# A change to a kernel

A Trainium2 kernel in Tile. Each change is traced through the code before it is run; then its result is given, and at the end why.

## The inputs

The reference program's inputs, by name, type and shape:

~~~text
x: float32 [16, 1024, 32, 32]
L0_conv_w_conv1: float32 [256, 1024]
L0_conv_bn1_s: float32 [256]
L0_conv_bn1_b: float32 [256]
L0_conv_wq: float32 [256, 256]
L0_conv_bnq_s: float32 [256]
L0_conv_bnq_b: float32 [256]
L0_conv_wk: float32 [256, 256]
L0_conv_bnk_s: float32 [256]
L0_conv_bnk_b: float32 [256]
L0_conv_wv: float32 [256, 256]
L0_conv_bnv_s: float32 [256]
L0_conv_bnv_b: float32 [256]
L0_conv_pos_h: float32 [256, 3, 1]
L0_conv_pos_w: float32 [256, 1, 3]
L0_conv_bnatt_s: float32 [256]
L0_conv_bnatt_b: float32 [256]
L0_conv_w_conv3: float32 [1024, 256]
L0_conv_bn3_s: float32 [1024]
L0_conv_bn3_b: float32 [1024]
L1_conv_w1: float32 [256, 1024, 1, 1]
L1_conv_w2: float32 [256, 256, 3, 3]
L1_conv_w3: float32 [1024, 256, 1, 1]
L1_conv_g1: float32 [256]
L1_conv_b1: float32 [256]
L1_conv_m1: float32 [256]
L1_conv_v1: float32 [256]
L1_conv_g2: float32 [256]
L1_conv_b2: float32 [256]
L1_conv_m2: float32 [256]
L1_conv_v2: float32 [256]
L1_conv_g3: float32 [1024]
L1_conv_b3: float32 [1024]
L1_conv_m3: float32 [1024]
L1_conv_v3: float32 [1024]
~~~

## The kernel

This version passes the check below.

~~~python
from contextlib import ExitStack
import concourse.bass as bass
import concourse.tile as tile
from concourse import mybir
from concourse._compat import with_exitstack
from concourse.ap import AP
F32 = mybir.dt.float32
AF = mybir.ActivationFunctionType
ALU = mybir.AluOpType
AX = mybir.AxisListType
P = 128
B, C, H, W = 16, 1024, 32, 32
HW = H * W
WID = 256
NC = C // P
NW = WID // P
HALF = HW // 2
HROWS = H // 2
KK = 9
HEAD_DIM = 8
EPS = 1e-5
RELU = AF.Relu
AHEAD = 4
CHUNKS = 12
EARLY = CHUNKS - 8
NJ = 4
JROWS = H // NJ
JPIX = JROWS * W
PW = W + 2
HALO = (JROWS + 2) * PW
NPOS = 4
G = P // HEAD_DIM
NH = NW * G
NU = 4
NT = H // 2
TILES = NT * NT
_PARAMS = [
    ("L0_conv_bn1_s", NW), ("L0_conv_bn1_b", NW),
    ("L0_conv_bnq_s", NW), ("L0_conv_bnq_b", NW),
    ("L0_conv_bnk_s", NW), ("L0_conv_bnk_b", NW),
    ("L0_conv_bnv_s", NW), ("L0_conv_bnv_b", NW),
    ("L0_conv_bnatt_s", NW), ("L0_conv_bnatt_b", NW),
    ("L0_conv_bn3_s", NC), ("L0_conv_bn3_b", NC),
    ("L1_conv_g1", NW), ("L1_conv_g2", NW), ("L1_conv_g3", NC),
    ("L1_conv_b1", NW), ("L1_conv_b2", NW), ("L1_conv_b3", NC),
    ("L1_conv_m1", NW), ("L1_conv_m2", NW), ("L1_conv_m3", NC),
    ("L1_conv_v1", NW), ("L1_conv_v2", NW), ("L1_conv_v3", NC),
    ("L0_conv_pos_h", 3 * NW), ("L0_conv_pos_w", 3 * NW),
]
_COL = {}
_NPAR = 0
for _n, _k in _PARAMS:
    _COL[_n] = _NPAR
    _NPAR += _k
_NBN = NW + NW + NC
@with_exitstack
def sa_bottleneck_kernel(ctx: ExitStack, tc: tile.TileContext, x, w1t, wqkvt, w3t, u1t, u2t, u3t, params, out):
    nc = tc.nc
    ctx.enter_context(tc.manual_schedule())
    const = ctx.enter_context(tc.tile_pool(name="const", bufs=1))
    wpool = ctx.enter_context(tc.tile_pool(name="wpool", bufs=3))
    xpool = ctx.enter_context(tc.tile_pool(name="xpool", bufs=CHUNKS))
    hpool = ctx.enter_context(tc.tile_pool(name="hpool", bufs=3))
    apool = ctx.enter_context(tc.tile_pool(name="apool", bufs=1))
    ppool = ctx.enter_context(tc.tile_pool(name="ppool", bufs=4))
    zpool = ctx.enter_context(tc.tile_pool(name="zpool", bufs=1))
    psum = ctx.enter_context(tc.tile_pool(name="psum", bufs=4, space=bass.MemoryType.PSUM))
    dram = ctx.enter_context(tc.tile_pool(name="dram", bufs=1, space=bass.MemoryType.DRAM))
    xs, xr = {}, {}
    def load_x(b, c):
        if b < B:
            t = xpool.tile([P, HW], F32, tag="x", name=f"x_{b}_{c}")
            (nc.scalar if b < AHEAD else nc.gpsimd).dma_start(t, x[b, c * P : (c + 1) * P, :])
            xs[b, c] = t
    def load_residual(b, c):
        if b < B:
            t = xpool.tile([P, HW], F32, tag="x", name=f"r_{b}_{c}")
            nc.gpsimd.dma_start(t, x[b, c * P : (c + 1) * P, :])
            xr[b, c] = t
    par = const.tile([P, _NPAR], F32, tag="par", name="par")
    nc.scalar.dma_start(par, params)
    uw = dram.tile([NU, P, NW, NU, WID], F32, tag="uw", name="uw")
    ws = dram.tile([2, P, NW, C], F32, tag="ws", name="ws")
    queue, ready = [], []
    def fetch(name, b):
        t = wpool.tile([P, 2048], F32, tag="w", name=f"{name}_{b}")
        if name[0] == "U":
            i = int(name[1])
            nc.sync.dma_start(t, uw[i].rearrange("p m j o -> p (m j o)"))
            ready.append((name, b, t.rearrange("p (m j o) -> p m j o", m=NW, j=NU)))
            return
        if name in ("w3", "u3"):
            nc.sync.dma_start(t, ws[name == "u3"].rearrange("p n o -> p (n o)"))
            ready.append((name, b, t.rearrange("p (n o) -> p n o", n=NW)))
            return
        src, n = {"w1": (w1t, WID), "wqkv": (wqkvt, 3 * WID), "u1": (u1t, WID)}[name]
        chunks = src.shape[0] // P
        view = t[:, : chunks * n].rearrange("p (c n) -> p c n", n=n)
        src = src.rearrange("(c p) n -> p c n", p=P)
        if b == 0 and name == "w1":
            for c in range(chunks):
                nc.sync.dma_start(view[:, c], src[:, c])
        else:
            nc.sync.dma_start(view, src)
        ready.append((name, b, view))
    def more_weights():
        if queue:
            fetch(*queue.pop(0))
    def take(name, b):
        at, of, t = ready.pop(0)
        assert (at, of) == (name, b), (at, of, name, b)
        return t
    def col(name, j, n=1):
        return par[:, _COL[name] + j : _COL[name] + j + n]
    def bn_block(name):
        return par[:, _COL[name] : _COL[name] + _NBN]
    bn_inv = const.tile([P, _NBN], F32, tag="bn_inv", name="bn_inv")
    bn_sh = const.tile([P, _NBN], F32, tag="bn_sh", name="bn_sh")
    bn_a = const.tile([P, _NBN], F32, tag="bn_a", name="bn_a")
    bn_r = const.tile([P, _NBN], F32, tag="bn_r", name="bn_r")
    bn_t = const.tile([P, _NBN], F32, tag="bn_t", name="bn_t")
    nc.vector.tensor_scalar(bn_a, bn_block("L1_conv_v1"), EPS, None, ALU.add)
    nc.scalar.activation(bn_r, bn_a, AF.Sqrt)
    nc.vector.reciprocal(bn_t, bn_r)
    nc.vector.tensor_mul(bn_t, bn_t, bn_a)
    nc.vector.tensor_add(bn_t, bn_t, bn_r)
    nc.vector.tensor_scalar(bn_t, bn_t, 0.5, None, ALU.mult)
    nc.vector.reciprocal(bn_r, bn_t)
    nc.vector.tensor_mul(bn_inv, bn_r, bn_block("L1_conv_g1"))
    nc.vector.tensor_mul(bn_t, bn_inv, bn_block("L1_conv_m1"))
    nc.vector.tensor_sub(bn_sh, bn_block("L1_conv_b1"), bn_t)
    members = const.tile([P, G], F32, tag="members", name="members")
    nc.gpsimd.memset(members, 1.0)
    for base, sign in ((0, 1), (HEAD_DIM - 1, -1)):
        nc.gpsimd.affine_select(
            out=members,
            in_=members,
            compare_op=ALU.is_ge,
            fill=0.0,
            base=base,
            pattern=[[-sign * HEAD_DIM, G]],
            channel_multiplier=sign,
        )
    offsets = const.tile([P, NW, NPOS], F32, tag="offsets", name="offsets")
    pos = const.tile([P, NW, G, NPOS], F32, tag="pos", name="pos")
    for n in range(NW):
        for half, name in enumerate(("L0_conv_pos_h", "L0_conv_pos_w")):
            nc.vector.tensor_tensor(
                offsets[:, n, 2 * half : 2 * half + 2],
                col(name, 3 * n, 2),
                col(name, 3 * n + 2).to_broadcast([P, 2]),
                ALU.subtract,
            )
        nc.vector.tensor_tensor(
            pos[:, n],
            members.unsqueeze(2).to_broadcast([P, G, NPOS]),
            offsets[:, n].unsqueeze(1).to_broadcast([P, G, NPOS]),
            ALU.mult,
        )
    ones = const.tile([P, P], F32, tag="ones", name="ones")
    nc.gpsimd.memset(ones, 1.0)
    eye = const.tile([P, P], F32, tag="eye", name="eye")
    nc.gpsimd.affine_select(
        out=eye, in_=ones, compare_op=ALU.is_equal, fill=0.0, base=0, pattern=[[-1, P]], channel_multiplier=1
    )
    def temporary(name):
        return ppool.tile([P, 2 * HW], F32, tag="t", name=name)
    def scaled_weights():
        scales = (col("L0_conv_bn3_s", 0, NC), bn_inv[:, 2 * NW : 2 * NW + NC])
        diags, scaled = [], []
        for scale in scales:
            diag = temporary("diag")[:, :C]
            nc.vector.tensor_tensor(
                diag.rearrange("p (o m) -> p o m", m=P),
                eye.unsqueeze(1).to_broadcast([P, NC, P]),
                scale.unsqueeze(2).to_broadcast([P, NC, P]),
                ALU.mult,
            )
            diags.append(diag)
        for src in (w3t, u3t):
            t = temporary("scaled").rearrange("p (n o) -> p n o", n=NW)
            nc.sync.dma_start(t, src.rearrange("(n p) o -> p n o", p=P))
            scaled.append(t)
        yield
        for which in range(2):
            row = psum.tile([P, C], F32, tag="ps", name="row")
            for half in range(2):
                nc.tensor.matmul(
                    row[:, halves(half)], ones, diags[which][:, halves(half)], start=True, stop=True
                )
            for n in range(NW):
                t = scaled[which][:, n, :]
                nc.vector.tensor_tensor(t, t, row, ALU.mult)
            nc.sync.dma_start(ws[which], scaled[which])
    def winograd_weights():
        n = 3 * WID
        for m in range(NW):
            first, second, third, fourth = (temporary("g") for _ in range(4))
            g = first[:, :n], first[:, n : 2 * n], second[:, :n]
            mid = second[:, n : 2 * n], third[:, :n]
            s, t = third[:, n : 2 * n], fourth[:, :n]
            def spread(g, dst, n):
                nc.vector.tensor_add(s[:, :n], g[0], g[2])
                nc.vector.tensor_scalar(t[:, :n], g[1], 0.5, None, ALU.mult)
                for to, op in zip(dst, (ALU.add, ALU.subtract)):
                    nc.vector.scalar_tensor_tensor(to, s[:, :n], 0.5, t[:, :n], ALU.mult, op)
            for i in range(3):
                nc.sync.dma_start(g[i], u2t[m * P : (m + 1) * P, i * n : (i + 1) * n])
            spread(g, mid, n)
            for i, row in enumerate((g[0], mid[0], mid[1], g[2])):
                u = xpool.tile([P, HW], F32, tag="x", name="u").rearrange("p (j o) -> p j o", j=NU)
                row = row.rearrange("p (j o) -> p j o", j=3)
                spread([row[:, j, :] for j in range(3)], (u[:, 1, :], u[:, 2, :]), WID)
                nc.vector.tensor_copy(u[:, 0, :], row[:, 0, :])
                nc.vector.tensor_copy(u[:, 3, :], row[:, 2, :])
                nc.sync.dma_start(uw[i][:, m], u)
    pads = []
    for name in ("kp", "vh"):
        t = const.tile([P, NW, H + 2, PW], F32, tag=name, name=name)
        nc.gpsimd.memset(t, 0.0)
        pads.append(t)
    kp, vh = pads
    def inside(t, n):
        return t[:, n, 1 : 1 + H, 1 : 1 + W]
    def rows(ap):
        return ap.rearrange("p (r w) -> p r w", w=W)
    def halves(half):
        return slice(half * HALF, (half + 1) * HALF)
    def reduce_conv(chunk, wt, evict, done=True):
        ps = [psum.tile([P, HW], F32, tag="ps", name="ps") for _ in range(NW)]
        for c in range(NC):
            src = chunk(c)
            for n in range(NW):
                for half in range(2):
                    nc.tensor.matmul(
                        ps[n][:, halves(half)],
                        wt[:, c, n * P : (n + 1) * P],
                        src[:, halves(half)],
                        start=(c == 0),
                        stop=(c == NC - 1),
                    )
            if c == NC - 1:
                for n in range(NW):
                    evict(n, ps[n])
                if done:
                    more_weights()
            yield c
    class Expand:
        def __init__(self, b, shift):
            self.b, self.shift, self.ahead = b, shift, []
        def seed(self):
            ps = psum.tile([P, HW], F32, tag="ps", name="ps")
            nc.scalar.activation(ps, xr[self.b, len(self.ahead)], AF.Identity)
            self.ahead.append(ps)
        def chunks(self, wt, src, then):
            for o in range(NC):
                ps = self.ahead[o]
                for half in range(2):
                    for n in range(NW):
                        nc.tensor.matmul(
                            ps[:, halves(half)],
                            wt[:, n, o * P : (o + 1) * P],
                            src[:, n, halves(half)],
                            start=False,
                            stop=(n == NW - 1),
                            skip_group_check=True,
                        )
                (self.seed if o + 2 < NC else then)()
                nc.scalar.activation(xr[self.b, o], ps, RELU, bias=self.shift(o), scale=1.0)
                if o == NC - 1:
                    more_weights()
                yield o
    def nothing():
        pass
    def first_conv(b, w1, done=True):
        h = hpool.tile([P, NW, HW], F32, tag="h", name=f"h_{b}")
        def evict(n, ps):
            nc.scalar.activation(
                h[:, n, :], ps, RELU, bias=col("L0_conv_bn1_b", n), scale=col("L0_conv_bn1_s", n)
            )
        hidden[b] = h
        yield from reduce_conv(lambda c: xs.pop((b, c)), w1, evict, done)
    hidden, projected, attended = {}, {}, {}
    def by_quarter(name, width, per):
        t = dram.tile([NJ, NW, P * per // HEAD_DIM, width], F32, tag=name, name=name)
        return t.rearrange("j n c w -> n c j w"), t.rearrange("j n (g d) w -> (j n g) (d w)", d=per)
    def project(b, wqkv, done=True):
        h = hidden.pop(b)
        def conv(which, n):
            ps = psum.tile([P, HW], F32, tag="ps", name="ps")
            at = which * WID + n * P
            for half in range(2):
                for m in range(NW):
                    nc.tensor.matmul(
                        ps[:, halves(half)],
                        wqkv[:, m, at : at + P],
                        h[:, m, halves(half)],
                        start=(m == 0),
                        stop=(m == NW - 1),
                    )
            return ps
        def norm(dst, src, name, n, func):
            nc.scalar.activation(
                dst, src, func,
                bias=col(f"L0_conv_{name}_b", n), scale=col(f"L0_conv_{name}_s", n),
            )
        def halo(name, which, func, pad):
            t = apool.tile([P, HEAD_DIM, HALO], F32, tag=name, name=f"{name}_{b}")
            moved[name] = t.rearrange("p d (r w) -> p d r w", w=PW)
            room, back = by_quarter(name, HALO, HEAD_DIM)
            for n in range(NW):
                norm(inside(pad, n), rows(conv(which, n)), name, n, func)
                block = pad[:, n]
                nc.sync.dma_start(
                    room[n], AP(block.tensor, block.offset, [block.ap[0], [JROWS * PW, NJ], [1, HALO]])
                )
                if n == NW - 1:
                    nc.gpsimd.dma_start(t.rearrange("p d w -> p (d w)"), back)
                yield name, n
        moved = projected[b] = {}
        yield from halo("bnk", 1, RELU, kp)
        q = ppool.tile([P, NW, HW], F32, tag="t", name=f"q_{b}")
        moved["q"] = apool.tile([P, HEAD_DIM, JPIX], F32, tag="qc", name=f"qc_{b}")
        room, back = by_quarter("q", JPIX, HEAD_DIM)
        for n in range(NW):
            norm(q[:, n, :], conv(0, n), "bnq", n, RELU)
            nc.sync.dma_start(room[n], q[:, n, :].rearrange("p (j w) -> p j w", j=NJ))
            if n == NW - 1:
                nc.gpsimd.dma_start(moved["q"].rearrange("p d w -> p (d w)"), back)
            yield "q", n
        for at in halo("bnv", 2, AF.Identity, vh):
            if at[1] == 0:
                ps = psum.tile([P, HW], F32, tag="ps", name="ps")
                for half in range(2):
                    for n in range(NW):
                        nc.tensor.matmul(
                            ps[n * G * NPOS : (n + 1) * G * NPOS, halves(half)],
                            pos[:, n].rearrange("p g t -> p (g t)"),
                            q[:, n, halves(half)],
                            start=True,
                            stop=True,
                        )
                by_offset = ppool.tile([P, 2 * HW], F32, tag="t", name="by_offset")[:, :HW]
                nc.scalar.activation(by_offset, ps, AF.Identity)
                pc = apool.tile([P, NPOS, JPIX], F32, tag="pc", name=f"pc_{b}")
                room, back = by_quarter("pos", JPIX, NPOS)
                by_offset = by_offset.rearrange("p (j w) -> p j w", j=NJ)
                for n in range(NW):
                    nc.sync.dma_start(room[n], by_offset[n * G * NPOS : (n + 1) * G * NPOS])
                nc.gpsimd.dma_start(pc.rearrange("p t w -> p (t w)"), back)
                moved["pos"] = pc
            elif done:
                more_weights()
            yield at
    def by_row(t):
        return t.rearrange("p d (r w) -> p d r w", w=W)
    def logits(b):
        qc, kc, pc = (projected[b][name] for name in ("q", "bnk", "pos"))
        e = apool.tile([P, KK, JPIX], F32, tag="e", name=f"e_{b}")
        for k in range(KK):
            i, j = divmod(k, 3)
            t = ppool.tile([P, HEAD_DIM, JPIX], F32, tag="t", name="prod")
            nc.vector.tensor_tensor(
                by_row(t), by_row(qc), kc[:, :, i : i + JROWS, j : j + W], ALU.mult
            )
            yield 2.3
            nc.vector.tensor_add(t[:, 0:4], t[:, 0:4], t[:, 4:8])
            nc.vector.tensor_add(t[:, 0:2], t[:, 0:2], t[:, 2:4])
            nc.vector.tensor_add(e[:, k, :], t[:, 0], t[:, 1])
            yield 2.4
        by_tap = e.rearrange("p (i j) n -> p i j n", i=3)
        shape = [P, 2, 3, JPIX]
        part = by_tap[:, 0:2]
        nc.vector.tensor_tensor(part, part, pc[:, 0:2].unsqueeze(2).to_broadcast(shape), ALU.add)
        shape = [P, 3, 2, JPIX]
        part = by_tap[:, :, 0:2]
        nc.vector.tensor_tensor(part, part, pc[:, 2:4].unsqueeze(1).to_broadcast(shape), ALU.add)
        yield 3.5
        def tree(op, dst):
            t = ppool.tile([P, 2 * HW], F32, tag="t", name="tree")[:, :HW]
            t = t.rearrange("p (k n) -> p k n", k=4)
            nc.vector.tensor_tensor(t, e[:, 0:4, :], e[:, 4:8, :], op)
            nc.vector.tensor_tensor(t[:, 0:2, :], t[:, 0:2, :], t[:, 2:4, :], op)
            nc.vector.tensor_tensor(dst, t[:, 0, :], t[:, 1, :], op)
            nc.vector.tensor_tensor(dst, dst, e[:, 8, :], op)
        mx = apool.tile([P, JPIX], F32, tag="mx", name="mx")
        tree(ALU.max, mx)
        yield 2.7
        nc.vector.tensor_tensor(e, e, mx.unsqueeze(1).to_broadcast([P, KK, JPIX]), ALU.subtract)
        yield 2.6
        yield None
        nc.scalar.activation(e, e, AF.Exp)
        yield 3.0
        se = apool.tile([P, JPIX], F32, tag="mx", name="se")
        tree(ALU.add, se)
        nc.vector.reciprocal(se, se)
        yield 3.9
        weights_of[b] = e, se
    weights_of = {}
    def weighted(b):
        e, se = weights_of.pop(b)
        vc = projected.pop(b)["bnv"]
        acc = ppool.tile([P, HEAD_DIM, JPIX], F32, tag="t", name="acc")
        def term(k, dst):
            i, j = divmod(k, 3)
            nc.vector.tensor_tensor(
                by_row(dst),
                rows(e[:, k, :]).unsqueeze(1).to_broadcast([P, HEAD_DIM, JROWS, W]),
                vc[:, :, i : i + JROWS, j : j + W],
                ALU.mult,
            )
        term(0, acc)
        yield 2.3
        for k in range(1, KK):
            t = ppool.tile([P, HEAD_DIM, JPIX], F32, tag="t", name="term")
            term(k, t)
            yield 2.3
            nc.vector.tensor_add(acc, acc, t)
            yield 2.3
        nc.vector.tensor_mul(acc, acc, se.unsqueeze(1).to_broadcast([P, HEAD_DIM, JPIX]))
        a = hpool.tile([P, NW, HW], F32, tag="h", name=f"a_{b}")
        room, back = by_quarter("a", JPIX, HEAD_DIM)
        nc.sync.dma_start(back, acc.rearrange("p d w -> p (d w)"))
        for n in range(NW):
            nc.gpsimd.dma_start(a[:, n, :].rearrange("p (j w) -> p j w", j=NJ), room[n])
        attended[b] = a
        side.ready[b] = side.vector + 2.3 + RELAY
        yield 2.3
    def finish_attended(b):
        if b in relu_done:
            return
        relu_done.add(b)
        for n in range(NW):
            nc.scalar.activation(
                attended[b][:, n, :], attended[b][:, n, :], RELU,
                bias=col("L0_conv_bnatt_b", n), scale=col("L0_conv_bnatt_s", n),
            )
    relu_done = set()
    def attend(b):
        yield from logits(b)
        yield from weighted(b)
    def last_conv(b):
        return Expand(b, lambda o: col("L0_conv_bn3_b", o))
    def reduce_one(b):
        def evict(n, ps):
            nc.scalar.activation(
                inside(vh, n), rows(ps), RELU, bias=bn_sh[:, n : n + 1], scale=bn_inv[:, n : n + 1]
            )
        yield from reduce_conv(lambda c: xr[b, c], take("u1", b), evict)
    def transform(b):
        SIGNS = ((0, 2, ALU.subtract), (1, 2, ALU.add), (2, 1, ALU.subtract), (1, 3, ALU.subtract))
        for i0, i1, op in SIGNS:
            t = zpool.tile([P, NW, NT, PW], F32, tag="tv", name="tv")
            nc.vector.tensor_tensor(
                t, vh[:, :, i0 : i0 + 2 * NT - 1 : 2, :], vh[:, :, i1 : i1 + 2 * NT - 1 : 2, :], op
            )
            v = ppool.tile([P, NU, NW, TILES], F32, tag="t", name="v")
            for j, (j0, j1, opj) in enumerate(SIGNS):
                nc.vector.tensor_tensor(
                    v[:, j].rearrange("p n (r w) -> p n r w", w=NT),
                    t[:, :, :, j0 : j0 + 2 * NT - 1 : 2],
                    t[:, :, :, j1 : j1 + 2 * NT - 1 : 2],
                    opj,
                )
            yield v
    def winograd_conv(b, forms, early):
        h2 = hpool.tile([P, NW, HW], F32, tag="h", name=f"h2_{b}")
        hidden_one[b] = h2
        image = h2.rearrange("p n (r two w) -> p two (n r) w", two=2, w=W)
        even, odd = ([image[:, parity, :, at::2] for at in range(2)] for parity in range(2))
        us, sums, firsts, diffs = {}, {}, {}, {}
        def small(name):
            return zpool.tile([P, NW * TILES], F32, tag=name, name=name, bufs=2)
        def by_tile(ap):
            return ap.rearrange("p (r w) -> p r w", w=NT)
        def products(i, j, at, start):
            if i not in us:
                us[i] = take(f"U{i}", b), early.pop(0)
                sums[i] = psum.tile([P, 2, NW * TILES], F32, tag="ps", name="ps")
            u, v = us[i]
            for n in range(NW):
                for m in range(NW):
                    nc.tensor.matmul(
                        sums[i][:, at, n * TILES : (n + 1) * TILES],
                        u[:, m, j, n * P : (n + 1) * P],
                        v[:, j, m, :],
                        start=(start and m == 0 and n == 0),
                        stop=(m == NW - 1),
                        skip_group_check=True,
                    )
        def first(i):
            products(i, 1, 0, True)
            firsts[i] = small("m1")
            nc.scalar.activation(firsts[i], sums[i][:, 0], AF.Identity)
        def third(i):
            products(i, 3, 1, True)
        def second(i):
            products(i, 2, 0, False)
            both = small("m12")
            nc.scalar.activation(both, sums[i][:, 0], AF.Identity)
            diffs[i] = small("d")
            nc.vector.scalar_tensor_tensor(diffs[i], firsts[i], 2.0, both, ALU.mult, ALU.subtract)
            return 0.7
        def last(i):
            products(i, 0, 0, False)
            more_weights()
            one, three = (by_tile(sums[i][:, at]) for at in range(2))
            two = by_tile(diffs[i])
            if i < 2:
                to = (even, odd)[i]
                nc.vector.tensor_tensor(to[1], two, three, ALU.subtract)
                nc.scalar.activation(to[0], one, AF.Identity)
                if i == 1:
                    for at in range(2):
                        nc.vector.tensor_tensor(even[at], even[at], odd[at], ALU.add)
            else:
                nc.vector.tensor_tensor(two, two, three, ALU.subtract)
                for at, z in enumerate((one, two)):
                    if i == 2:
                        nc.vector.tensor_tensor(even[at], even[at], z, ALU.add)
                    nc.vector.tensor_tensor(odd[at], odd[at], z, ALU.subtract)
            if i == 0:
                early.append(next(forms))
            return (4.7, 2.0, 3.5, 2.1)[i]
        early.append(next(forms))
        for part, i in (
            (third, 0), (first, 0), (third, 1), (second, 0), (first, 1), (last, 0), (second, 1),
            (third, 2), (first, 2), (last, 1), (third, 3), (first, 3), (second, 2), (second, 3),
            (last, 2), (last, 3),
        ):
            yield part, part(i) or 0.0
    hidden_one = {}
    def finish_winograd(b):
        h2 = hidden_one[b]
        for n in range(NW):
            nc.scalar.activation(
                h2[:, n, :], h2[:, n, :], RELU,
                bias=bn_sh[:, NW + n : NW + n + 1], scale=bn_inv[:, NW + n : NW + n + 1],
            )
    def expand_last(b):
        return Expand(b, lambda o: bn_sh[:, 2 * NW + o : 2 * NW + o + 1])
    class Side:
        def __init__(self):
            self.tensor = self.vector = 0.0
            self.jobs, self.ready = [], {}
        def add(self, b):
            self.jobs.append((b, attend(b), self.tensor + RELAY))
        def step(self):
            b, parts, at = self.jobs[0]
            self.vector = max(self.vector, at)
            if self.waits:
                self.tensor = max(self.tensor, self.vector + 0.5)
                self.vector = self.tensor
                self.waits = False
            cost = next(parts, "end")
            if cost == "end":
                self.jobs.pop(0)
            elif cost is None:
                self.waits = True
            else:
                self.vector += cost
        waits = False
        def run(self):
            while self.jobs and max(self.vector + 0.5 * self.waits, self.jobs[0][2]) < self.tensor:
                self.step()
        def passes(self, us, leave=True):
            self.tensor += us
            if leave:
                self.run()
        def other(self, us):
            self.vector = max(self.vector, self.tensor) + us
        def finish(self, b):
            while any(job[0] == b for job in self.jobs):
                self.step()
        def until(self, us):
            self.tensor = max(self.tensor, us)
            self.run()
    CHUNK, GROUP, RELAY = 3.43, 1.72, 13.0
    side = Side()
    def along(main):
        for _ in main:
            side.passes(CHUNK)
    def cycle(b, conv3):
        side.until(side.ready[b])
        along(conv3.chunks(take("w3", b), attended.pop(b), nothing))
        along(reduce_one(b))
        forms = transform(b)
        early = []
        def form():
            early.append(next(forms))
            side.other(4.0)
        more = b + 2 < B
        if AHEAD <= b + 2 < B:
            for c in first_conv(b + 2, take("w1", b + 2)):
                if c + EARLY < NC:
                    load_x(b + 2, c + EARLY)
                if c in (0, 3):
                    form()
                side.passes(CHUNK)
        else:
            form()
            side.until(side.vector)
            form()
        for c in range(EARLY):
            load_residual(b + 1, c)
        last = expand_last(b)
        for at, (_, cost) in enumerate(winograd_conv(b, forms, early)):
            side.other(cost)
            if not more and at in (12, 14):
                last.seed()
            side.passes(GROUP, leave=b < 2)
        if more:
            for at in project(b + 2, take("wqkv", b + 2)):
                if at == ("bnk", 0):
                    finish_winograd(b)
                elif at[0] == "bnv":
                    last.seed()
                side.passes(CHUNK)
            side.passes(2.0)
            side.add(b + 2)
        else:
            finish_winograd(b)
        following = last_conv(b + 1) if b + 1 < B else None
        for o in last.chunks(
            take("u3", b), hidden_one.pop(b), following.seed if following else nothing
        ):
            nc.scalar.dma_start(out[b, o * P : (o + 1) * P, :], xr.pop((b, o)))
            if 0 < o:
                load_next(b, o - 1)
            if o == NC - 1:
                load_next(b, o)
            side.passes(CHUNK)
            if following and b + 1 in attended and (
                o == NC - 1 or side.ready[b + 1] + 8 < side.tensor
            ):
                finish_attended(b + 1)
        if following:
            side.finish(b + 1)
            finish_attended(b + 1)
        return following
    def load_next(b, o):
        if o + EARLY < NC:
            load_residual(b + 1, o + EARLY)
        elif b + 3 >= AHEAD:
            load_x(b + 3, o + EARLY - NC)
    queue += [("w1", 0), ("wqkv", 0)]
    for b in range(B):
        queue += [("w3", b), ("u1", b)]
        if AHEAD <= b + 2 < B:
            queue.append(("w1", b + 2))
        queue += [(f"U{i}", b) for i in range(NU)]
        if b + 2 < B:
            queue.append(("wqkv", b + 2))
        queue.append(("u3", b))
    def start_conv(b, done=False):
        for c in first_conv(b, w1, done):
            if b + 1 < AHEAD:
                load_x(b + 1, c)
            elif c + EARLY < NC:
                load_residual(0, c + EARLY)
            yield c
    for c in range(NC):
        load_x(0, c)
    more_weights()
    more_weights()
    w1, wqkv = take("w1", 0), take("wqkv", 0)
    scaling = scaled_weights()
    next(scaling)
    for c in start_conv(0):
        if c == 1:
            next(scaling, None)
            winograd_weights()
            more_weights()
        side.passes(CHUNK)
    for _ in project(0, wqkv, False):
        side.passes(CHUNK)
    for c in range(EARLY):
        load_residual(0, c)
    side.add(0)
    along(start_conv(1))
    along(start_conv(2))
    for _ in project(1, wqkv):
        side.passes(CHUNK)
    side.add(1)
    along(start_conv(3, True))
    side.finish(0)
    conv3 = last_conv(0)
    for _ in range(2):
        conv3.seed()
    finish_attended(0)
    for b in range(B):
        conv3 = cycle(b, conv3)
def kernel(**inputs):
    import numpy as _np
    import concourse.bacc as _bacc
    import concourse.tile as _tile
    from concourse import mybir as _mybir
    from concourse.bass_utils import run_bass_kernel_spmd as _run
    a = {name: _np.asarray(v) for name, v in inputs.items()}
    def columns(v):
        v = v.reshape(-1, P, v.size // v.shape[0])
        return v.transpose(1, 0, 2).reshape(P, -1)
    layout = {
        "x": a["x"].reshape(B, C, HW),
        "w1t": a["L0_conv_w_conv1"].T,
        "wqkvt": _np.concatenate([a[f"L0_conv_w{n}"].T for n in "qkv"], axis=1),
        "w3t": a["L0_conv_w_conv3"].T,
        "u1t": a["L1_conv_w1"].reshape(WID, C).T,
        "u2t": a["L1_conv_w2"].transpose(1, 2, 3, 0).reshape(WID, KK * WID),
        "u3t": a["L1_conv_w3"].reshape(C, WID).T,
        "params": _np.concatenate([columns(a[name]) for name, _ in _PARAMS], axis=1),
    }
    nc = _bacc.Bacc("TRN2", target_bir_lowering=False, num_devices=1)
    arrays, args = {}, []
    for name, v in layout.items():
        v = _np.ascontiguousarray(v)
        arrays[f"in_{name}_dram"] = v
        args.append(
            nc.dram_tensor(f"in_{name}_dram", v.shape, _mybir.dt.from_np(v.dtype), kind="ExternalInput").ap()
        )
    args.append(nc.dram_tensor("out_0_dram", (B, C, HW), _mybir.dt.float32, kind="ExternalOutput").ap())
    with _tile.TileContext(nc) as tc:
        sa_bottleneck_kernel(tc, *args)
    r = _run(nc, [arrays], core_ids=[0])
    return r.results[0]["out_0_dram"].reshape(B, C, H, W)
~~~

## The check

Each version is built for the chip and then run in the instruction-level simulator with its race detector on. The run must end, and the outputs must be finite and agree with the reference within bounds. A version can fail by a data race, a semaphore race, a deadlock, NaN or inf, wrong values, a read of memory that it has not written, or a refusal by the build. The simulator fills memory that was never written with NaN and refuses most reads of bytes that still belong to an earlier tile. Tile gives a tile its slot at its first write; tiles of one tag take their slots in the order in which the code first writes them, while other ready work may be reordered; a deadlock over slots is found when the kernel is built. The race detector takes semaphore waits and drains, with what follows from them, as order. Queue order serves between TensorE's matmuls and transposes, except in the row-tile case below; on another engine it does not order a compute instruction's write after an earlier compute instruction's read, whatever the distance. It also counts as data races, when nothing orders them, two engines on one PSUM bank and 32-partition quadrant, reads included; two matmuls from different row tiles of one tiling mode into one bank and quadrant; and two Pool instructions in which different Q7 cores both read or both write the same 16 partitions, the cores being counted from each operand's start partition. A wait on an engine's compute instruction covers its earlier compute instructions. Most reads of SBUF or PSUM bytes last written under another tensor's name are refused, padding included.

## Change 1, to the kernel above

~~~diff
--- before.py
+++ after.py
@@ -93,7 +93,8 @@
             nc.sync.dma_start(t, ws[name == "u3"].rearrange("p n o -> p (n o)"))
             ready.append((name, b, t.rearrange("p (n o) -> p n o", n=NW)))
             return
-        src, n = {"w1": (w1t, WID), "wqkv": (wqkvt, 3 * WID), "u1": (u1t, WID)}[name]
+        src = {"w1": w1t, "wqk": wqkvt[:, : 2 * WID], "wv": wqkvt[:, 2 * WID :], "u1": u1t}[name]
+        n = src.shape[1]
         chunks = src.shape[0] // P
         view = t[:, : chunks * n].rearrange("p (c n) -> p c n", n=n)
         src = src.rearrange("(c p) n -> p c n", p=P)
@@ -194,6 +195,10 @@
             nc.sync.dma_start(ws[which], scaled[which])
     def winograd_weights():
         n = 3 * WID
+        sizes = {"bnk": HEAD_DIM * HALO, "qc": HEAD_DIM * JPIX, "bnv": HEAD_DIM * HALO, "e": KK * JPIX}
+        rooms = [apool.tile([P, size], F32, tag=tag, name="u") for tag, size in sizes.items()]
+        def room_for(m, i):
+            return rooms[2 * m + i // 2][:, i % 2 * HW :][:, :HW]
         for m in range(NW):
             first, second, third, fourth = (temporary("g") for _ in range(4))
             g = first[:, :n], first[:, n : 2 * n], second[:, :n]
@@ -208,7 +213,7 @@
                 nc.sync.dma_start(g[i], u2t[m * P : (m + 1) * P, i * n : (i + 1) * n])
             spread(g, mid, n)
             for i, row in enumerate((g[0], mid[0], mid[1], g[2])):
-                u = xpool.tile([P, HW], F32, tag="x", name="u").rearrange("p (j o) -> p j o", j=NU)
+                u = room_for(m, i).rearrange("p (j o) -> p j o", j=NU)
                 row = row.rearrange("p (j o) -> p j o", j=3)
                 spread([row[:, j, :] for j in range(3)], (u[:, 1, :], u[:, 2, :]), WID)
                 nc.vector.tensor_copy(u[:, 0, :], row[:, 0, :])
@@ -247,31 +252,34 @@
             yield c
     class Expand:
         def __init__(self, b, shift):
-            self.b, self.shift, self.ahead = b, shift, []
-        def seed(self):
+            self.b, self.shift, self.ahead = b, shift, {}
+        def seed(self, o):
             ps = psum.tile([P, HW], F32, tag="ps", name="ps")
-            nc.scalar.activation(ps, xr[self.b, len(self.ahead)], AF.Identity)
-            self.ahead.append(ps)
-        def chunks(self, wt, src, then):
-            for o in range(NC):
-                ps = self.ahead[o]
+            nc.scalar.activation(ps, xr[self.b, o], AF.Identity)
+            self.ahead[o] = ps
+        def begin(self, wt, src):
+            self.wt, self.src = wt, src
+        def chunks(self, of, then=()):
+            following = [(self, o) for o in of[2:]] + list(then)
+            for at, o in enumerate(of):
+                ps = self.ahead.pop(o)
                 for half in range(2):
                     for n in range(NW):
                         nc.tensor.matmul(
                             ps[:, halves(half)],
-                            wt[:, n, o * P : (o + 1) * P],
-                            src[:, n, halves(half)],
+                            self.wt[:, n, o * P : (o + 1) * P],
+                            self.src[:, n, halves(half)],
                             start=False,
                             stop=(n == NW - 1),
                             skip_group_check=True,
                         )
-                (self.seed if o + 2 < NC else then)()
+                if at < len(following):
+                    into, which = following[at]
+                    into.seed(which)
                 nc.scalar.activation(xr[self.b, o], ps, RELU, bias=self.shift(o), scale=1.0)
                 if o == NC - 1:
                     more_weights()
                 yield o
-    def nothing():
-        pass
     def first_conv(b, w1, done=True):
         h = hpool.tile([P, NW, HW], F32, tag="h", name=f"h_{b}")
         def evict(n, ps):
@@ -284,16 +292,17 @@
     def by_quarter(name, width, per):
         t = dram.tile([NJ, NW, P * per // HEAD_DIM, width], F32, tag=name, name=name)
         return t.rearrange("j n c w -> n c j w"), t.rearrange("j n (g d) w -> (j n g) (d w)", d=per)
-    def project(b, wqkv, done=True):
+    def project(b, wqk, wv, done=True):
         h = hidden.pop(b)
         def conv(which, n):
             ps = psum.tile([P, HW], F32, tag="ps", name="ps")
-            at = which * WID + n * P
+            wt, at = (wqk, which * WID) if which < 2 else (wv, 0)
+            wt, at = wt(), at + n * P
             for half in range(2):
                 for m in range(NW):
                     nc.tensor.matmul(
                         ps[:, halves(half)],
-                        wqkv[:, m, at : at + P],
+                        wt[:, m, at : at + P],
                         h[:, m, halves(half)],
                         start=(m == 0),
                         stop=(m == NW - 1),
@@ -327,6 +336,8 @@
             nc.sync.dma_start(room[n], q[:, n, :].rearrange("p (j w) -> p j w", j=NJ))
             if n == NW - 1:
                 nc.gpsimd.dma_start(moved["q"].rearrange("p d w -> p (d w)"), back)
+                if done:
+                    more_weights()
             yield "q", n
         for at in halo("bnv", 2, AF.Identity, vh):
             if at[1] == 0:
@@ -580,77 +591,103 @@
     def along(main):
         for _ in main:
             side.passes(CHUNK)
-    def cycle(b, conv3):
+    def cycle(b, conv3, held):
         side.until(side.ready[b])
-        along(conv3.chunks(take("w3", b), attended.pop(b), nothing))
-        along(reduce_one(b))
+        conv3.begin(take("w3", b), attended.pop(b))
+        along(conv3.chunks(range(NC)))
+        if AHEAD <= b + 2 < B:
+            for c in first_conv(b + 2, take("w1", b + 2)):
+                if c + EARLY < NC:
+                    load_x(b + 2, c + EARLY)
+                side.passes(CHUNK)
+        last = expand_last(b)
+        for c in reduce_one(b):
+            if held and c in (5, 6):
+                held.seed(c - 1)
+            side.passes(CHUNK)
         forms = transform(b)
         early = []
         def form():
             early.append(next(forms))
             side.other(4.0)
-        more = b + 2 < B
-        if AHEAD <= b + 2 < B:
-            for c in first_conv(b + 2, take("w1", b + 2)):
-                if c + EARLY < NC:
-                    load_x(b + 2, c + EARLY)
-                if c in (0, 3):
-                    form()
-                side.passes(CHUNK)
-        else:
-            form()
-            side.until(side.vector)
+        parts = None
+        if b + 2 < B:
+            wqk, wv = once(lambda: take("wqk", b + 2)), once(lambda: take("wv", b + 2))
+            parts = project(b + 2, wqk, wv)
+        form()
+        for at in range(4 if parts else 0):
+            next(parts)
+            if at == 1:
+                form()
+            side.passes(CHUNK)
+        if not parts:
+            if held:
+                expand(held, (4, 5))
             form()
         for c in range(EARLY):
             load_residual(b + 1, c)
-        last = expand_last(b)
         for at, (_, cost) in enumerate(winograd_conv(b, forms, early)):
             side.other(cost)
-            if not more and at in (12, 14):
-                last.seed()
+            if not parts and at in (12, 14):
+                at = at // 2 - 6
+                held.seed(6 + at) if held else last.seed(at)
             side.passes(GROUP, leave=b < 2)
-        if more:
-            for at in project(b + 2, take("wqkv", b + 2)):
-                if at == ("bnk", 0):
+        if parts:
+            for at in range(2):
+                next(parts)
+                if at == 0:
                     finish_winograd(b)
-                elif at[0] == "bnv":
-                    last.seed()
-                side.passes(CHUNK)
-            side.passes(2.0)
+                last.seed(at)
+                side.passes(CHUNK + 2.0 * (at == 0))
             side.add(b + 2)
         else:
             finish_winograd(b)
+            if held:
+                expand(held, (6, 7), [(last, 0), (last, 1)])
         following = last_conv(b + 1) if b + 1 < B else None
-        for o in last.chunks(
-            take("u3", b), hidden_one.pop(b), following.seed if following else nothing
-        ):
+        last.begin(take("u3", b), hidden_one.pop(b))
+        leave = B - 3 < b + 1 < B
+        expand(last, range(4 if leave else NC), [(following, 0), (following, 1)] if following else [])
+        if following:
+            side.finish(b + 1)
+            finish_attended(b + 1)
+        return following, last if leave else None
+    def once(get):
+        got = []
+        def value():
+            if not got:
+                got.append(get())
+            return got[0]
+        return value
+    def expand(last, of, then=()):
+        b = last.b
+        for o in last.chunks(of, then):
             nc.scalar.dma_start(out[b, o * P : (o + 1) * P, :], xr.pop((b, o)))
-            if 0 < o:
+            if o != of[0]:
                 load_next(b, o - 1)
-            if o == NC - 1:
+            if o == of[-1]:
                 load_next(b, o)
             side.passes(CHUNK)
-            if following and b + 1 in attended and (
+            if b + 1 in attended and b + 1 < B and (
                 o == NC - 1 or side.ready[b + 1] + 8 < side.tensor
             ):
                 finish_attended(b + 1)
-        if following:
-            side.finish(b + 1)
-            finish_attended(b + 1)
-        return following
     def load_next(b, o):
         if o + EARLY < NC:
             load_residual(b + 1, o + EARLY)
         elif b + 3 >= AHEAD:
             load_x(b + 3, o + EARLY - NC)
-    queue += [("w1", 0), ("wqkv", 0)]
+    queue += [("w1", 0), ("wqk", 0), ("wv", 0)]
     for b in range(B):
-        queue += [("w3", b), ("u1", b)]
+        queue.append(("w3", b))
         if AHEAD <= b + 2 < B:
             queue.append(("w1", b + 2))
+        queue.append(("u1", b))
+        if b + 2 < B:
+            queue.append(("wqk", b + 2))
         queue += [(f"U{i}", b) for i in range(NU)]
         if b + 2 < B:
-            queue.append(("wqkv", b + 2))
+            queue.append(("wv", b + 2))
         queue.append(("u3", b))
     def start_conv(b, done=False):
         for c in first_conv(b, w1, done):
@@ -663,7 +700,7 @@
         load_x(0, c)
     more_weights()
     more_weights()
-    w1, wqkv = take("w1", 0), take("wqkv", 0)
+    w1, wqk = take("w1", 0), take("wqk", 0)
     scaling = scaled_weights()
     next(scaling)
     for c in start_conv(0):
@@ -671,25 +708,26 @@
             next(scaling, None)
             winograd_weights()
             more_weights()
+            wv = take("wv", 0)
         side.passes(CHUNK)
-    for _ in project(0, wqkv, False):
+    for _ in project(0, lambda: wqk, lambda: wv, False):
         side.passes(CHUNK)
     for c in range(EARLY):
         load_residual(0, c)
     side.add(0)
     along(start_conv(1))
     along(start_conv(2))
-    for _ in project(1, wqkv):
+    for _ in project(1, lambda: wqk, lambda: wv):
         side.passes(CHUNK)
     side.add(1)
     along(start_conv(3, True))
     side.finish(0)
-    conv3 = last_conv(0)
-    for _ in range(2):
-        conv3.seed()
+    conv3, held = last_conv(0), None
+    for o in range(2):
+        conv3.seed(o)
     finish_attended(0)
     for b in range(B):
-        conv3 = cycle(b, conv3)
+        conv3, held = cycle(b, conv3, held)
 def kernel(**inputs):
     import numpy as _np
     import concourse.bacc as _bacc
~~~

### Trace

1. Hunks in order.
 - `fetch`: "wqkv" splits into "wqk" (2 x 512 floats) and "wv" (2 x 256), wpool tag "w", 3 slots.
 - `winograd_weights`: the `u` staging moves from xpool to four apool tiles (bnk, qc, bnv, e).
 - `Expand`: seeds are indexed by chunk; `begin` and partial `chunks`.
 - `project`: two lazy weights, an extra `more_weights` at the last q.
 - `cycle`: first_conv moves before reduce_one; four of project's six parts move before winograd_conv; the second halves of batches 13 and 14 are held over.
 - `expand` with the conditions of its `load_next` calls, queue, prologue: matching edits.

2. Staging rooms. Sizes are 8*340=2720, 8*256=2048, 2720 and 9*256=2304 floats. `rooms[2 * m + i // 2][:, i % 2 * HW :][:, :HW]` uses index 0..3 and at most 2048 floats. Each later tile of those tags has the same byte size and is written whole (`back` DMA, or the nine taps of e) before it is read. Closed.

3. Weight order. The prologue fetches w1, wqk, wv; project(1) then fetches w3_0 at the last q and u1_0 at the last bnv; conv 3 fetches wqk_2. In cycle 0, w3's last chunk fetches U0, reduce fetches U1, q1 fetches U2, `last` 0..3 fetch U3, wv_2, u3_0, w3_1, bnv fetches u1_1, u3's last chunk wqk_3. The takes w3, u1, wqk, U0..U3, wv, u3 match. For b=2 the start is w3_2, w1_4, u1_2, and it matches too. Each fetch follows the last use of some slot.

4. Tail weights. In b=13, `leave` is true (13 < 14 < 16), so u3_13 is kept. In b=14: U0 after w3, U1 after reduce, U2 at `last` 0 (before third 2 takes it), U3 at `last` 1, u3_14, w3_15, then held chunk 7 fetches u1_15. Three slots hold at every point. b=15 is the same, with the queue empty at the end. Closed.

5. xpool in the tail. In cycle 14, r_14 takes 8 slots and r_13_6, r_13_7 two; four loads of r_15 make 14 against 12. Does r_15_2 wait for ever? It is on the Pool queue and waits for the out DMA of held chunk 6. That chunk needs u3_13, h2_13 and a PSUM seed, none from a later Pool DMA. Closed.

6. hpool, 3 slots. In cycle 0 h_2, h_3 and h2_0 are live; a_1 comes after h2_0 and takes h_2's slot after bnv. In the tail a_15, h2_13 and h2_14 make three. PSUM in the tail: reduce 2 plus two held seeds is 4. Closed.

7. vh: reduce_one writes it, four forms read it (two `form()`, one at winograd's start, one in `last` 0), and bnv writes it afterwards. The value order is right.

8. ppool tag "t" has 4 slots. The moved project part writes `q` (tag "t") before winograd, and q lives until the pos matmul in bnv, after winograd. The forms v are also tag "t". Beside them stands `weighted`, with `acc` and one `term`. Formerly q came after winograd. Is the count still feasible in cycle 0, where no first_conv gives the attention time?

9. The model by hand. Tensor is 48.02 after project(0); job 0 begins at 61.02. Its pause falls at 112.12, with tensor 113.19, so it ends at 161.49, ready[0]=174.49. Job 1 was due at 136.48, so it goes on from 161.49; its logits reach 212.59. In cycle 0 tensor is 174.49+3.43k. At k=12 (215.65) Exp is issued; vector 218.65, then 222.55 at k=13. At k=15 acc and term 1 are issued (227.15); at k=16 (229.37) the add of term 1 (229.45).

10. `form()`: v0, vector 233.45. Part bnk0, tensor 232.80, nothing. Part bnk1 with v1, vector 237.45, tensor 236.23, nothing. Part q0 writes q; tensor 239.66, term 2 is issued, vector 239.75. Part q1, tensor 243.09: add 2 (242.05), then term 3 (244.35). The add of term 3 is not issued. Then `early.append(next(forms))` in winograd_conv writes v2.

11. Slots in that order: acc, v0, v1, q fill all four. Term 2 waits for v0, which TensorE frees in `last` 0. That is reachable: third 0, first 0, third 1, second 0, first 1 and `last` 0 need only v0, v1, ACT evictions and two sums tiles. Term 2 uses that slot, add 2 frees it, term 3 takes it.

12. Now v2 needs a slot while acc, v1, q and term 3 hold all four.
 - acc is held to the end of weighted.
 - q is held until the pos matmul after winograd on TensorE.
 - v1 is freed by `last` 1, which follows third 2 on TensorE, and third 2 reads v2.
 - term 3 is freed by `nc.vector.tensor_add(acc, acc, t)`, written on VectorE after v2.

 In code order on VectorE this is a closed cycle: v2 waits for add 3 or `last` 1, and both wait for v2.

13. Can the cycle open? It would if the ready add 3 were moved ahead of the blocked v2 on VectorE. The kernel enters `tc.manual_schedule()`, and its `Side` model places VectorE work by hand, which speaks for the written order being kept; the scheduler's lines are not printed. The Trainium skill states that VectorE's queue is strict FIFO, so nothing moves on the chip.

14. Does the old order stand under the same reading? There add 1 was done, the forms gave v0, v1, v2 beside acc, exactly 4. A term after that waits for v0, and v3 for v1 at `last` 1, which no longer needs a later form. It closes, so the extra live q is what breaks it.

15. Later cycles from b=2 to b=13 have first_conv between, about 27 us more, so weighted is normally over before the forms. Cycle 0 is met first.

16. Forecast: values, races, weights and memory hold. The fault met first is the slot cycle on tag "t" in cycle 0, found as the kernel is built; it escapes if the builder lifts the pending add over the blocked form.

Verdict before the run: it deadlocks (chance of passing: 36 in 100).

### Result

The version deadlocked.

~~~text
DeadlockException: Deadlock detected!
Tile wv_2_1006 (needed by I-1007, InstDMACopy from kernel.py::105) is waiting for a slot of tag 'w' of pool 'wpool' (bufs=3); all of that tag's slots are held by U1_0_857, U2_0_911, U3_0_970.
Tile v_927 (needed by I-928, InstTensorTensor from kernel.py::470) is waiting for a slot of tag 't' of pool 'ppool' (bufs=4); all of that tag's slots are held by acc_847, q_2_891, term_914, v_886.
If the tiles on a line above must be live at the same time, raise bufs= for their tag or give some of them another tag.
  line 760, in kernel: with _tile.TileContext(nc) as tc:
~~~

## Trying a fix

Step 12 already found this. `v_927` is v2, `v_886` v1, `term_914` term 3, with `acc_847` and `q_2_891` beside them. The `wv_2_1006` line follows, since `last` 1 never frees `U1_0_857`. `q` must end before winograd; its last reader is the pos matmul.

~~~diff
--- before.py
+++ after.py
@@ -337,9 +337,4 @@
             if n == NW - 1:
                 nc.gpsimd.dma_start(moved["q"].rearrange("p d w -> p (d w)"), back)
-                if done:
-                    more_weights()
-            yield "q", n
-        for at in halo("bnv", 2, AF.Identity, vh):
-            if at[1] == 0:
                 ps = psum.tile([P, HW], F32, tag="ps", name="ps")
                 for half in range(2):
@@ -361,5 +356,9 @@
                 nc.gpsimd.dma_start(pc.rearrange("p t w -> p (t w)"), back)
                 moved["pos"] = pc
-            elif done:
+                if done:
+                    more_weights()
+            yield "q", n
+        for at in halo("bnv", 2, AF.Identity, vh):
+            if at[1] and done:
                 more_weights()
             yield at
~~~

The pos matmul now follows the last q, so q and by_offset free their slots without any form. At v2 only acc, v0, v1 and term 3 remain; `last` 0 frees v0 without VectorE work behind v2. Then v3 can wait for `last` 1. The new risk is by_offset waiting on ACT for add 2, which needs nothing that stands behind by_offset on ACT. Weight order and SBUF total stay the same. A fault hidden in later cycles or the tail is the main doubt. Chance of passing: 73 in 100.

The patched version passed the check.

The run confirms that the build and the check pass, not each hunk alone; the patched version was not run on a chip. The patch cures the fault and keeps the four early parts. The pos matmul now follows q's second norm directly, and the charge `CHUNK + 2.0 * (at == 0)` should move with it. "`q` must end before winograd" says more than the message does: add 3 placed before v2 would also free a slot for v2, though whether that alone passes was not run.

## Why change 1 failed

The rule comes from the message: a tile waits until a slot of its tag is released, so its first write may not wait for a release that itself waits for that write, through data or through the order of an engine's instructions. A release that is merely written later is no fault: term 2 waits for v0, which `last` 0 frees. In the passing kernel `q` was first written after the convolution, so during the forms the tag held at most acc, the forms and a term.

On a chip. The build stops while the instructions are being ordered, so no program exists and nothing reaches a chip.

The trace in hindsight. Steps 8 to 12 decided it; the `Side` arithmetic of steps 9 and 10 recounts.

Step 14 is false in "v3 for v1 at `last` 1". In the passing kernel, add 2 is issued at first 1 (tensor 242.05, vector 240.45), before v3, so v3 can take the slot that term 2 leaves.

Step 15 is slightly off. By the same arithmetic the first form of cycle 2 comes at tensor 521.65 and vector 523.06: all eight adds are issued, but the final multiply of `weighted` is not, so acc is still live there. No term is, and the multiply is issued after q0, before v2.

Step 13 rested on unprinted scheduler lines. The result settles that the pending add was not lifted over the blocked form; that `manual_schedule()` is the reason is likely. No second fault showed: the patched version passed.

To carry over. When a tile's first write moves ahead of a phase but its last reader stays behind it, recount the tag's live tiles through that phase in the written order of the engine, including interleaved side work whose releasing instruction comes later.
